# A change to a kernel

A Trainium2 kernel in raw Bass. Each change is traced through the code before it is run; then its result is given, and at the end why.

## The inputs

From the reference program:

~~~python
kernel_name = 'mk_audio_tower_d1_tok_audfeat512_r4_428c8b'
~~~

The reference program's inputs, by name, type and shape:

~~~text
x: float32 [16, 512, 128]
L0_tok_W0: float32 [128, 1024]
L0_tok_b0: float32 [128]
L0_tok_pos0: float32 [1, 127, 128]
L0_tok_W1: float32 [128, 2048]
L0_tok_b1: float32 [128]
L0_tok_pos1: float32 [1, 63, 128]
L0_tok_W2: float32 [128, 4096]
L0_tok_b2: float32 [128]
L0_tok_pos2: float32 [1, 31, 128]
L0_tok_scale_emb: float32 [3, 128]
L0_attn_w_qkv: float32 [384, 128]
L0_attn_w_agg: float32 [128, 128]
L0_attn_b_agg: float32 [128]
L0_ffn_expert_weights: float32 [1024, 2]
L0_ffn_expert_indices: int32 [1024, 2]
L0_ffn_w1: float32 [8, 128, 512]
L0_ffn_w2: float32 [8, 512, 128]
~~~

## The kernel

This version passes the check below. Parts that the changes do not touch are left out, as marked.

~~~python
from contextlib import ExitStack
import concourse.bass as bass
from concourse import mybir
F32 = mybir.dt.float32
F32R = mybir.dt.float32r
I32 = mybir.dt.int32
U32 = mybir.dt.uint32
ALU = mybir.AluOpType
ACT = mybir.ActivationFunctionType
AX_X = mybir.AxisListType.X
P = 128
BATCH, CTX = 16, 512
# ... lines 13 to 15 left out
N = sum(N_SCALE)
N0, N1 = P, N - P
TILE_N = (N0, N1)
NE = N + 1
NB = -(-N // 32)
# ... lines 21 to 24 left out
HEADS, DH = 8, 16
HALF = HEADS // 2
# ... lines 27 to 31 left out
FFN_B = -(-T_FFN // N)
FJ = 2 * FFN_B
COLS = FJ * TOP_K
def ffn_rows(b, t):
    return max(0, min(TILE_N[t], T_FFN - N * b - P * t))
# ... lines 37 to 41 left out
SPANS = (((0, N0),), ((0, 80), (80, N1)))
E0 = 7
ROUND_TILES = (3, 3, 3, 3, 3, 3, 3, 2)
ROUNDS = len(ROUND_TILES)
ROUND = max(ROUND_TILES)
TILES_BEFORE = [sum(ROUND_TILES[:n]) for n in range(ROUNDS + 1)]
assert TILES_BEFORE[-1] == N_TILES
WT_PARTS = ((0, 4), (4, 8), (8, 16), (16, 24), (24, 32), (32, 40), (40, 48), (48, 56))
X_SUBS = (2, 2)
X_PARTS = (tuple((0, 0, 256 * m, 256 * m + 256, ph, ph + 2) for m in range(2) for ph in (0, 2))
# ... lines 52 to 55 left out
UNITS = (*short(0, 0), (2, 0, ((0, 31, 0, 8),)), *short(0, 4), *short(1, 0), (2, 1, ((0, 31, 0, 8),)), *short(1, 4))
FIRST = 3
# ... lines 58 to 64 stand in the diff
C_TILE = C_LT + 64
C_SGN = C_TILE + N_TILES * EXPERTS
# ... lines 67 to 73 left out
def steps_of(u):
    scale, g, pieces = UNITS[u]
# ... lines 76 to 103 left out
def build(nc, x0, x1, wt, pos, bias, wqkv, wagg, bagg, consts, ew, ei, w1, w2, z0, out):
    with ExitStack() as ctx:
        def sb(name, shape, dt=F32):
            return ctx.enter_context(nc.sbuf_tensor(name, shape, dt))
        def sem(name):
            return ctx.enter_context(nc.semaphore(name))
# ... lines 110 to 113 left out
        wagg_sb = sb("wagg_sb", [P, P])
# ... lines 115 to 119 left out
        hb = sb("hb", [P, 4, 2, P])
# ... lines 121 to 128 left out
        q_hi = sb("q_hi", [P, 2, 2, NE], F32R)
        q_lo = sb("q_lo", [P, 2, 2, NE], F32R)
        k_a = sb("k_a", [P, 2, 2, NE], F32R)
        k_b = sb("k_b", [P, 2, 2, NE], F32R)
        v_aug = sb("v_aug", [P, 2, 2, HEADS, 32])
        nmax = sb("nmax", [P, 2, HALF, 32], F32R)
        probs = sb("probs", [P, 2, HALF, 2, NE])
        o_raw = sb("o_raw", [P, 2, NB, 32])
        warm = {ACT.Exp: sb("warm_exp", [P, 1]), ACT.Gelu: sb("warm_gelu", [P, 1])}
        o_tok = sb("o_tok", [P, 2, NB, 32])
        rden = sb("rden", [P, 2, NB])
        o_sb = sb("o_sb", [P, NB, 2, DH])
        o_T = sb("o_T", [P, NB * 32])
# ... lines 142 to 154 left out
        zero = sb("zero", [P, P])
# ... lines 156 to 165 left out
                nc.sbuf_tensor("ahead1", [P, 16 + COLS, EXPERTS], F32) as ahead1, \
# ... lines 167 to 171 left out
        h1k = sb("h1k", [P, FFN_B, 2, P])
        h1 = sb("h1", [P, 2, 2, P])
        def x_shape(g):
            return [P, X_SUBS[g], PHASES, CTX // PHASES, GROUP // X_SUBS[g]]
        with nc.sbuf_tensor("x_raw0", x_shape(0), F32) as x_raw0, \
                nc.sbuf_tensor("x_hi0", x_shape(0), F32R) as x_hi0, \
                nc.sbuf_tensor("x_raw1", x_shape(1), F32) as x_raw1, \
                nc.sbuf_tensor("x_hi1", x_shape(1), F32R) as x_hi1, \
                nc.sbuf_tensor("w_raw", [P, TAPS, P], F32) as w_raw, \
                nc.sbuf_tensor("w_hi", [P, TAPS, P], F32R) as w_hi:
            pass
        with nc.sbuf_tensor("x_lo0", x_shape(0), F32R) as x_lo0, \
                nc.sbuf_tensor("x_gap0", x_shape(0), F32), \
                nc.sbuf_tensor("x_lo1", x_shape(1), F32R) as x_lo1, \
                nc.sbuf_tensor("x_gap1", x_shape(1), F32), \
                nc.sbuf_tensor("w_lo", [P, TAPS, P], F32R) as w_lo:
# ... lines 188 to 191 left out
        w1_now = sb("w1_now", [P, ROUND, FFN])
        w2_now = sb("w2_now", [P, ROUND, FC, P])
        hidT = sb("hidT", [P, ROUND, FC, P])
        zsT = sb("zsT", [P, ROUND, P])
        y_sb = sb("y_sb", [P, 2, ROUND, P])
        g_sb = sb("g_sb", [P, FJ, TOP_K, P])
        nmaxT = sb("nmaxT", [P, NE], F32R)
        sel_r = sb("sel_r", [P, 2, P], F32R)
# ... lines 200 to 205 stand in the diff
        consts_in, small_in = sem("consts_in"), sem("small_in")
        wqkv_in, agg_in = sem("wqkv_in"), sem("agg_in")
# ... lines 208 to 212 left out
        pads_set, psum_set = sem("pads_set"), sem("psum_set")
# ... lines 214 to 221 left out
        z_ready, z_turned, zT_ready = sem("z_ready"), sem("z_turned"), sem("zT_ready")
        q_done, k_done, v_done = sem("q_done"), sem("k_done"), sem("v_done")
        q_hi_ready, q_ready = sem("q_hi_ready"), sem("q_ready")
        k_hi_ready, k_ready, v_ready = sem("k_hi_ready"), sem("k_ready"), sem("v_ready")
        k_b_ready, max_in = sem("k_b_ready"), sem("max_in")
        s1_done, max_ready = sem("s1_done"), sem("max_ready")
        max_half, max_placed, nmaxT_ready = sem("max_half"), sem("max_placed"), sem("nmaxT_ready")
        s2_done, probs_ready = sem("s2_done"), sem("probs_ready")
        pv_done, o_raw_ready, o_tok_ready = sem("pv_done"), sem("o_raw_ready"), sem("o_tok_ready")
        rden_ready, o_ready, oT_ready = sem("rden_ready"), sem("o_ready"), sem("oT_ready")
        agg_done, h1_ready = sem("agg_done"), sem("h1_ready")
# ... lines 233 to 239 left out
        y_in = [sem(f"y_in{t}") for t in range(2)]
        scattered = [sem(f"scattered{i}") for i in range(2)]
        zs_in, zs_turned, zsT_ready = sem("zs_in"), sem("zs_turned"), sem("zsT_ready")
# ... lines 243 to 249 stand in the diff
            def load_wt(n):
                lo, hi = WT_PARTS[n]
                sp.dma_start(w_raw[:, lo:hi], wt[:, lo:hi]).then_inc(wt_in[n], 16)
            def load_x(m):
                g, sub, lo, hi, p0, p1 = X_PARTS[m]
                ms = slice(lo // PHASES, hi // PHASES)
                sp.dma_start(x_raw[g][:, sub, p0:p1, ms], x_of[g][:, sub, p0:p1, ms]).then_inc(x_in[m], 16)
# ... lines 257 to 314 left out
            for c in range(BATCH + 1):
                n = c - E0
                if n == -1:
                    for i in range(2):
                        sp.wait_ge(scattered[i], 16 * TOP_K * len([b for b, t in FFN_TILES if b % 2 == i]))
# ... lines 320 to 322 left out
                if 0 <= n < ROUNDS - 2:
                    load_zs(n + 2)
                if c == BATCH - 1:
# ... lines 326 to 332 stand in the diff
                if c > FFN_B:
                    store_h1(c - 1)
            sp.wait_ge(final_out, 16 * sum(len(spans) for spans in SPANS))
            for i in range(2):
                sp.wait_ge(stored[i], 32 * len([b for b in range(FFN_B, BATCH) if b % 2 == i]))
        @block.gpsimd
        def _(pool):
            g = nc.gpsimd
            g.memset(zero[:], 0.0).then_inc(zero_set, 1)
# ... lines 342 to 381 left out
            def scatter(b, t, k):
                n, col = ffn_rows(b, t), table(b, t) * TOP_K + k
                g.indirect_dma_start(
                    z_dram, bass.IndirectOffsetOnAxis(ap=slot_u[0:n, col:col + 1], axis=0),
                    z2[0:n, b % 2, t, k, :], None).then_inc(scattered[b % 2], 16)
# ... lines 387 to 409 left out
            def fetch_w2(n):
                if not 0 <= n < ROUNDS:
                    return
                for i in range(ROUND_TILES[n]):
                    e = pool.value_load(te_i[0:1, TILES_BEFORE[n] + i:TILES_BEFORE[n] + i + 1],
                                        min_val=0, max_val=EXPERTS - 1)
                    if n:
# ... lines 417 to 429 stand in the diff
                if n == 0:
                    pool.wait_ge(w2_in, 16)
                fetch_w2(n)
                if 0 <= b < FFN_B:
                    two_rows(b)
                    if paced:
                        first_scores(c, 1)
                    scatter(b, 0, 0)
# ... lines 438 to 446 stand in the diff
                if n >= 0:
                    fetch_w1(n + 1, 0, 2)
                if 0 < n <= ROUNDS and paced:
# ... lines 450 to 453 left out
                if n >= 0:
                    fetch_w1(n + 1, 2, ROUND)
# ... lines 456 to 466 stand in the diff
            def h_copy(b):
# ... lines 468 to 471 left out
                s.copy(h_sb[:], m_ps[:, 1, 0:2 * P].rearrange("p (t d) -> p t d", t=2)).then_inc(h_ready, 1)
            def zT_copy(b):
                act.wait_ge(z_turned, b + 1)
                s.copy(zT[:], m_ps[:, 2, 0:N]).then_inc(zT_ready, 1)
            def q_high(b):
                act.wait_ge(q_done, b + 1)
                s.copy(q_hi[:, b % 2, :, 0:N],
                       m_ps[:, 0, 0:2 * N].rearrange("p (u n) -> p u n", u=2)).then_inc(q_hi_ready, 1)
            def k_high(b):
                act.wait_ge(k_done, b + 1)
                s.activation(k_a[:, b % 2, :, 0:N], m_ps[:, 1, 0:2 * N].rearrange("p (u n) -> p u n", u=2),
# ... lines 483 to 510 stand in the diff
                act.wait_ge(hid_done, TILES_BEFORE[n] + i + 1)
                s.activation(hidT[:, i].rearrange("p c s -> p (c s)"), e_ps[:] if i % 2 else m_ps[:, 1, :],
# ... lines 513 to 515 left out
            def hi_w(n):
                lo, hi = WT_PARTS[n]
                act.wait_ge(wt_in[n], 16)
                s.copy(w_hi[:, lo:hi], w_raw[:, lo:hi]).then_inc(w_hi_ready, 1)
            def hi_x(m):
                g, sub, lo, hi, p0, p1 = X_PARTS[m]
# ... lines 522 to 542 left out
            counts_copy()
# ... lines 544 to 560 stand in the diff
                gelu(n, 3)
                if experts:
                    load_table(ACT.Exp)
# ... lines 564 to 571 left out
                    hi_x(7)
# ... lines 573 to 586 stand in the diff
        def _(dve):
            v = nc.vector
            v.memset(m_ps[:], 0.0).then_inc(psum_set, 1)
            def hT_evac(u):
                scale, g, pieces = UNITS[u]
                bank = s_ps[:, u] if u < FIRST else e_ps
                dve.wait_ge(tok_done, u + 1)
                at = 0
                for i, (first, n, b0, nb) in enumerate(pieces):
# ... lines 596 to 605 left out
            def lo_w(n):
                lo, hi = WT_PARTS[n]
# ... lines 608 to 690 left out
            def k_low(b):
                dve.wait_ge(k_hi_ready, b + 1)
                v.scalar_tensor_tensor(out=k_a[:, b % 2, :, 0:N],
                                       in0=m_ps[:, 1, 0:2 * N].rearrange("p (u n) -> p u n", u=2),
                                       scalar=c_sb[:, C_LOW:C_LOW + 1], in1=k_a[:, b % 2, :, 0:N].bitcast(F32),
                                       op0=ALU.mult, op1=ALU.add).then_inc(k_ready, 1)
            def v_copy(b):
                dve.wait_ge(v_done, b + 1)
                if b < 2:
                    dve.wait_ge(pads_set, 2)
                v.tensor_copy(v_aug[:, b % 2, :, :, 0:DH],
# ... lines 702 to 713 stand in the diff
                dve.wait_ge(max_placed, b + 1)
                v.scalar_tensor_tensor(out=q_lo[:, b % 2, :, 0:N], in0=q_lo[:, b % 2, :, 0:N].bitcast(F32),
                                       scalar=c_sb[:, C_UP:C_UP + 1],
                                       in1=m_ps[:, 2, 0:N].unsqueeze(1).to_broadcast([P, 2, N]),
# ... lines 718 to 724 stand in the diff
                            o_raw[:].rearrange("p r j i -> p (r j i)")).then_inc(o_tok_ready, 1)
            def norm(b):
                dve.wait_ge(o_tok_ready, b + 1)
                v.reciprocal(rden[:], o_tok[:, :, :, DH]).then_inc(rden_ready, 1)
                dve.wait_ge(rden_ready, b + 1)
                v.tensor_tensor(o_sb[:].rearrange("p j r d -> p r j d"), o_tok[:, :, :, 0:DH],
                                rden[:].unsqueeze(3).to_broadcast([P, 2, NB, DH]), ALU.mult).then_inc(o_ready, 1)
                dve.wait_ge(o_ready, b + 1)
                if b:
                    dve.wait_ge(agg_done, b)
                v.transpose(o_T[:], o_sb[:].rearrange("p j r d -> p (j r d)")).then_inc(oT_ready, 1)
            def residual(b):
                dve.wait_ge(agg_done, b + 1)
                dve.wait_ge(hb_ready, b + 1)
                if b < FFN_B:
                    dst = h1k[:, b]
                else:
# ... lines 742 to 754 stand in the diff
                    v.tensor_tensor(o_sb[:, :, r, :], o_tok[:, r, :, 0:DH],
                                    rden[:, r].unsqueeze(2).to_broadcast([P, NB, DH]), ALU.mult).then_inc(o_ready, 1)
                dve.wait_ge(o_ready, b + 2)
                dve.wait_ge(agg_done, b)
# ... lines 759 to 768 stand in the diff
                for t in range(2):
                    v.bn_stats(stats2[:, t, :], h1k[:, b, t, :]).then_inc(stats2_ready, 1)
# ... lines 771 to 773 left out
            def ffn_z(b):
                dve.wait_ge(rstd2_ready, b + 1)
                if b >= 2:
                    dve.wait_ge(scattered[b % 2], 16 * TOP_K * 2 * (b // 2))
# ... lines 778 to 794 stand in the diff
                m = ROUND_TILES[n]
                dve.wait_ge(zs_turned, n + 1)
                v.tensor_copy(zsT[:, 0:m, :].rearrange("p i s -> p (i s)"), e_ps[:, 0:m * P]).then_inc(zsT_ready, 1)
                v.tensor_copy(slot_w[:, TILES_BEFORE[n]:TILES_BEFORE[n + 1]], zs[:, 0:m, WEIGHT]).then_inc(slot_w_ready, 1)
                v.tensor_copy(idx_u[:, TILES_BEFORE[n]:TILES_BEFORE[n + 1]], zs[:, 0:m, ID]).then_inc(idx_ready, 1)
            def y_evac(n):
                if not 0 <= n < ROUNDS:
                    return
                m = ROUND_TILES[n]
                dve.wait_ge(y_done, n + 1)
                if n >= 2:
                    dve.wait_ge(y_out[n % 2], 16 * sum(ROUND_TILES[n % 2:n:2]))
                dve.wait_ge(slot_w_ready, n + 1)
                v.tensor_tensor(y_sb[:, n % 2, 0:m, :], e_ps[:, 0:m * P].rearrange("p (i d) -> p i d", i=m),
                                slot_w[:, TILES_BEFORE[n]:TILES_BEFORE[n + 1]].unsqueeze(2).to_broadcast([P, m, P]),
                                ALU.mult).then_inc(y_ready, 1)
# ... lines 811 to 831 left out
            for c in range(-2, BATCH + 1):
                n = c - E0
                if (c - 1, 1) in UNIT_ENDS:
# ... lines 835 to 841 stand in the diff
                    lo_x(7)
                if 0 <= c - 2 < FFN_B:
# ... lines 844 to 854 stand in the diff
                if c == BATCH - 1:
                    nmaxT_copy(c)
                elif c >= 0:
                    take_max(c)
                if c - 1 >= 0:
                    turn(c - 1)
                if (c, 0) in UNIT_ENDS:
                    hT_evac(UNIT_ENDS[(c, 0)])
                if n >= 0:
                    zsT_evac(n + 1)
# ... lines 865 to 876 left out
                    ln_z(c + 2)
# ... lines 878 to 897 stand in the diff
        def _(pe):
            def tok(u, k, i, c):
                scale, g, pieces = UNITS[u]
                part = [n for n, (lo, hi) in enumerate(WT_PARTS) if lo == TAP_AT[scale] + c]
# ... lines 902 to 913 left out
                bank = s_ps[:, u] if u < FIRST else e_ps
                ms = slice(m0, m0 + (n - 1) * step + 1, step)
                if subs == 1:
                    dst = bank[:, at:at + n * nb].rearrange("p (n b) -> p n b", n=n)
                    src = x_part[:, s0, c % PHASES, ms, :]
                else:
                    dst = bank[:, at:at + n * nb].rearrange("p (s n b) -> p s n b", s=subs, n=n)
                    src = x_part[:, s0:s0 + subs, c % PHASES, ms, :]
                mm = pe.matmul(dst, w_part[:, t, :], src,
# ... lines 923 to 925 left out
            def tok_waits(u, k, i, c):
                scale, g, pieces = UNITS[u]
                taps = range(c, c + 2) if u == 0 else range(PATCHES[scale])
                if k == 0:
                    if i == 0 and u > FIRST:
                        pe.wait_ge(hT_ready, u)
                    pe.wait_ge(x_hi_ready, x_parts_for(scale, g, pieces[i], taps))
                elif k == 1:
                    pe.wait_ge(x_lo_ready, x_parts_for(scale, g, pieces[i], taps))
            def keep(much, done, count):
# ... lines 936 to 942 stand in the diff
                    u, k, i, c = left.pop(0)
# ... lines 944 to 962 left out
            def project_q(b):
                pe.wait_ge(zT_ready, b + 1)
                if b >= 2:
                    pe.wait_ge(o_raw_ready, b - 1)
                elif b == 1:
                    pe.wait_ge(v_ready, 1)
                for u in range(2):
                    mm = pe.matmul(m_ps[:, 0, u * N:(u + 1) * N], wqkv_sb[:, u, :], zT[:], start=True, stop=True)
                mm.then_inc(q_done, 1)
            def project_k(b):
# ... lines 973 to 976 left out
                for u in range(2):
                    mm = pe.matmul(m_ps[:, 1, u * N:(u + 1) * N], wqkv_sb[:, 2 + u, :], zT[:], start=True, stop=True)
                mm.then_inc(k_done, 1)
            def project_v(b):
                pe.wait_ge(q_ready, b + 1)
                pe.matmul(m_ps[:, 0, 0:P], zT[:, 0:N0], wqkv_sb[:, 4, :], start=True, stop=True)
                pe.matmul(m_ps[0:N1, 0, P:2 * P], zT[:, N0:N], wqkv_sb[:, 4, :], start=True,
# ... lines 984 to 992 stand in the diff
                if blk == 0:
# ... lines 994 to 996 left out
                    if b:
                        pe.wait_ge(probs_ready, 4 * b)
# ... lines 999 to 1001 left out
                else:
                    pe.wait_ge(max_ready, 4 * b + 2)
                for u in range(2):
# ... lines 1005 to 1062 stand in the diff
                    mm = pe.matmul(m_ps[:, 2, P * blk:P * blk + w], nmax[0:n, blk].rearrange("p t r -> p (t r)"),
                                   ident_r[0:n, 0:w], start=True, stop=True)
                mm.then_inc(max_placed, 1)
            def s2(b, blk):
                if blk == 0:
                    pe.wait_ge(max_ready, 4 * b + 4)
                else:
                    pe.wait_ge(probs_ready, 4 * b + 2)
                for u in range(2):
                    four(s_ps, k_a[:, b % 2], q_hi[:, b % 2], blk, u, u == 0, False)
                pe.wait_ge(max_in, b + 1)
                for u in range(2):
                    mm = four(s_ps, k_b[:, b % 2], q_lo[:, b % 2], blk, u, False, u == 1)
# ... lines 1076 to 1107 stand in the diff
                pe.wait_ge(zs_in, 16 * (n + 1))
                if n:
                    pe.wait_ge(hidT_ready, TILES_BEFORE[n - 1] + 2)
                else:
                    pe.wait_ge(hT_ready, len(UNITS))
                    pe.wait_ge(w2_in, 16)
                for i in range(ROUND_TILES[n]):
                    mm = pe.transpose(e_ps[:, i * P:(i + 1) * P], zs[:, i, 0:P], ident)
                mm.then_inc(zs_turned, 1)
# ... lines 1117 to 1132 left out
            def down(n, lo, hi):
                if not 0 <= n < ROUNDS:
                    return
                for i in range(lo, min(hi, ROUND_TILES[n])):
                    pe.wait_ge(w2_ready, TILES_BEFORE[n] + i + 1)
                    if i == 0:
                        pe.wait_ge(hidT_ready, TILES_BEFORE[n + 1])
                        pe.wait_ge(zsT_ready, min(n + 2, ROUNDS))
                    for c in range(FC):
                        mm = pe.matmul(e_ps[:, i * P:(i + 1) * P], hidT[:, i, c, :],
                                       w2_now[:, i, c, :],
                                       start=(c == 0), stop=(c == FC - 1))
                    if i == ROUND_TILES[n] - 1:
                        mm.then_inc(y_done, 1)
# ... lines 1147 to 1149 left out
            for u in range(FIRST):
                for s in steps_of(u):
                    if s[3] == 0 or u == 0 and s[3] % 2 == 0:
                        tok_waits(*s)
                        if u == 2 and s[1:3] == (2, 0):
# ... lines 1155 to 1157 left out
                            for i, at in enumerate((C_ONES, C_TRI)):
                                pe.matmul(s_ps[:, 3, i * cols:(i + 1) * cols], c_sb[:, at:at + P], oh,
                                          start=True, stop=True).then_inc(counted, 1)
                    tok(*s)
            pe.wait_ge(consts_r, 1)
            pe.wait_ge(psum_set, 1)
# ... lines 1164 to 1195 stand in the diff
                p1, p2, pm, p3, p4 = PLAN.get(c, (0, 0, 0, 0, 0))
                if here:
                    s1(c, 0)
                if ahead1:
# ... lines 1200 to 1217 stand in the diff
                    h_turn(c + 2)
                tok_some(p2)
                if here:
                    place_max(c)
                if n >= 0:
                    zs_turn(n + 1)
                tok_some(pm)
                if here:
                    s2(c, 0)
# ... lines 1227 to 1240 stand in the diff
    c[:, C_IDENT:C_IDENT + P] = np.eye(P)
    c[:, C_TRI:C_TRI + P] = np.triu(np.ones((P, P)), 1)
# ... lines 1243 to 1247 left out
    lower = np.arange(P) % 32 >= DH
# ... lines 1249 to 1302 left out
~~~

## The check

Each version is built for the chip and then run in the instruction-level simulator with its race detector on. The run must end, and the outputs must be finite and agree with the reference within bounds. A version can fail by a data race, a semaphore race, a deadlock, NaN or inf, wrong values, a read of memory that it has not written, or a refusal by the build. The simulator fills memory that was never written with NaN and refuses most reads of bytes that still belong to an earlier tile.

## Change 1, to the kernel above

~~~diff
--- before.py
+++ after.py
@@ -58,7 +58,9 @@
 UNIT_AT = {0: 0, 1: 127, 2: 190}
 PLAN = {-2: (6, 22, 0, 0, 0), -1: (4, 8, 0, 2, 6), 0: (18, 8, 0, 10, 12), 1: (4, 10, 4, 10, 20), 2: (4, 10, 4, 10, 20),
         3: (4, 10, 4, 10, 20), 4: (4, 10, 4, 10, 20), 5: (4, 10, 4, 10, 20), 6: (4, 10, 4, 10, 20)}
-KEEP = {BATCH - 1: 3, BATCH: 6}
+LAST_ZEROS = 6
+FIRSTS = (0, 1, 2, 0)
+SECOND = (1, 2, 0, 1)
 C_IDENT, C_TRI, C_ONES, C_IOTA = 0, P, 2 * P, 3 * P
 C_THR = C_IOTA + COLS * EXPERTS
 C_LT = C_THR + P
@@ -200,6 +202,8 @@
         s_ps = ctx.enter_context(nc.psum_tensor("s_ps", [P, 4, 512], F32))
         m_ps = ctx.enter_context(nc.psum_tensor("m_ps", [P, 3, 512], F32))
         e_ps = ctx.enter_context(nc.psum_tensor("e_ps", [P, 512], F32))
+        def pair_of(banks):
+            return m_ps[:, 1:3] if banks == 2 else s_ps[:, 2 * banks:2 * banks + 2]
         z_dram = nc.dram_tensor("z_slots", (N_TILES * P, ROW), F32, kind="Internal").ap()
         y_dram = nc.dram_tensor("y_rows", (T_FFN * TOP_K + N_TILES * P, P), F32, kind="Internal").ap()
         ident = c_sb[:, C_IDENT:C_IDENT + P]
@@ -243,7 +247,7 @@
         w1_ready, w2_ready, hid_done, hidT_ready = sem("w1_ready"), sem("w2_ready"), sem("hid_done"), sem("hidT_ready")
         y_done, y_ready = sem("y_done"), sem("y_ready")
         y_out = [sem(f"y_out{i}") for i in range(2)]
-        combined, final_out = sem("combined"), sem("final_out")
+        combined, final_out = [sem(f"combined{t}") for t in range(2)], sem("final_out")
         block = ctx.enter_context(nc.Block())
         @block.sync
         def _(sp):
@@ -326,7 +330,7 @@
                     load_y()
                 if c == BATCH:
                     for t in range(2):
-                        sp.wait_ge(combined, (2, 6)[t])
+                        sp.wait_ge(combined[t], (2, 4)[t])
                         for lo, hi in SPANS[t]:
                             sp.dma_start(out[0:FFN_B].rearrange("b n d -> n b d")[P * t + lo:P * t + hi],
                                          h1k[lo:hi, :, t, :]).then_inc(final_out, 16)
@@ -417,13 +421,20 @@
                         pool.wait_ge(y_done, n)
                     g.tensor_copy(w2_now[:, i].rearrange("p c d -> p (c d)"),
                                   w2_sb[:, bass.ds(e, 1), :, :].rearrange("p a c d -> p (a c d)")).then_inc(w2_ready, 1)
+            def combine(k):
+                pool.wait_ge(y_in[1], 16 * (len(SPANS[1]) + 1))
+                if k:
+                    pool.wait_ge(combined[1], 2)
+                for n, lo, hi in ((N1, 0, FFN_B - 1), (ffn_rows(FFN_B - 1, 1), FFN_B - 1, FFN_B)):
+                    g.tensor_tensor(h1k[0:n, lo:hi, 1, :], h1k[0:n, lo:hi, 1, :],
+                                    g_sb[0:n, FFN_B + lo:FFN_B + hi, k, :], ALU.add).then_inc(combined[1], 1)
             for c in range(-2, BATCH):
                 n, b = c - E0, c - 2
                 if n == 0:
                     pool.wait_ge(w1_in, 16)
                     pool.wait_ge(tok_done, len(UNITS))
                     fetch_w1(0, 0, ROUND)
-                paced = c < BATCH - 1 and b != FFN_B - 1
+                paced = c < BATCH - 1
                 if 0 <= b - 1 < FFN_B - 1:
                     first_scores(c, 0)
                     scatter(b - 1, 1, 1)
@@ -438,9 +449,8 @@
                     if paced:
                         second_scores(c, 0)
                     scatter(b, 0, 1)
-                    if not paced:
+                    if b == FFN_B - 1:
                         scatter(b, 1, 0)
-                        scatter(b, 1, 1)
                 if 0 < n <= ROUNDS and paced:
                     first_scores(c, 1)
                 scatter_y(n - 1, 0)
@@ -456,11 +466,13 @@
                 if 0 < n <= ROUNDS and paced:
                     second_scores(c, 1)
                 scatter_y(n - 1, 2)
-                if 0 <= b < FFN_B and paced:
+                if 0 <= b < FFN_B:
                     second_scores(c, 1)
-                    scatter(b, 1, 0)
+                    scatter(b, 1, 1 if b == FFN_B - 1 else 0)
                 if 0 <= c - 1 < FFN_B:
                     ffn_rstd(c - 1)
+            combine(0)
+            combine(1)
         @block.scalar
         def _(act):
             s = nc.scalar
@@ -483,28 +495,30 @@
                              ACT.Copy, scale=c_sb[:, C_SGN:C_SGN + 1]).then_inc(k_hi_ready, 1)
             def exps(b, blk):
                 n = TILE_N[blk]
-                if b < BATCH - 1:
-                    act.wait_ge(s2_done, 2 * b + blk + 1)
+                act.wait_ge(s2_done, 2 * b + blk + 1)
                 for f in range(2):
-                    if b == BATCH - 1:
-                        act.wait_ge(s2_done, 2 * b + 2 * blk + f + 1)
                     s.activation(probs[0:n, blk, 2 * f:2 * f + 2].rearrange("p t u n -> p t (u n)"),
                                  s_ps[0:n, 2 * f:2 * f + 2, 0:2 * NE], ACT.Exp,
                                  scale=DH ** -0.5).then_inc(probs_ready, 1)
             def half_nmaxT_copy(b):
                 act.wait_ge(max_placed, b + 1)
-                s.copy(nmaxT[0:64], m_ps[0:64, 2, 0:NE]).then_inc(max_half, 1)
+                s.copy(nmaxT[0:64], e_ps[0:64, 0:NE]).then_inc(max_half, 1)
             def o_raw_copy(b):
                 act.wait_ge(pv_done, b + 1)
                 if b:
                     act.wait_ge(o_tok_ready, b)
                 s.copy(o_raw[:].rearrange("p r j i -> p r (j i)")[:, :, 0:N],
                        m_ps[:, 0, 0:2 * N].rearrange("p (r n) -> p r n", r=2)).then_inc(o_raw_ready, 1)
-            def last_raw_copy(b):
-                act.wait_ge(o_tok_ready, b)
-                for r in range(2):
-                    act.wait_ge(pv_done, b + 1 + r)
-                    s.copy(o_raw[:, r].rearrange("p j i -> p (j i)")[:, 0:N], m_ps[:, r, 0:N]).then_inc(o_raw_ready, 1)
+            def last_v_copy(b):
+                act.wait_ge(v_done, b + 1)
+                s.copy(v_aug[:, b % 2, :, :, 0:DH],
+                       m_ps[:, 0, 0:2 * P].rearrange("p (t h d) -> p t h d", t=2, h=HEADS)).then_inc(v_ready, 1)
+            def last_exps(b):
+                for i, (banks, f, blk) in enumerate(zip(SECOND, (0, 0, 1, 1), (0, 1, 0, 1))):
+                    n = TILE_N[blk]
+                    act.wait_ge(s2_done, 2 * b + i + 1)
+                    s.activation(probs[0:n, blk, 2 * f:2 * f + 2].rearrange("p t u n -> p t (u n)"),
+                                 pair_of(banks)[0:n, :, 0:2 * NE], ACT.Exp, scale=DH ** -0.5).then_inc(probs_ready, 1)
             def gelu(n, i):
                 if not (0 <= n < ROUNDS and i < ROUND_TILES[n]):
                     return
@@ -544,17 +558,22 @@
             act.wait_ge(consts_in, 16)
             load_table(ACT.Exp)
             act.wait_ge(pads_set, 1)
-            for c in range(-2, BATCH + 1):
+            for c in range(-2, BATCH):
                 n = c - E0
                 experts = 0 <= n < ROUNDS
+                if c == BATCH - 1:
+                    half_nmaxT_copy(c)
+                    o_raw_copy(c - 1)
+                    last_exps(c)
+                    continue
                 if 0 <= c + 1 < BATCH:
                     zT_copy(c + 1)
+                if n == 0:
+                    o_raw_copy(c - 1)
                 if experts:
                     load_table(ACT.Gelu)
                 gelu(n, 0)
-                if c == BATCH:
-                    last_raw_copy(c - 1)
-                elif c - 1 >= 0:
+                if c - 1 >= 0 and n != 0:
                     o_raw_copy(c - 1)
                 gelu(n, 1)
                 gelu(n, 2)
@@ -573,14 +592,14 @@
                 if c == 0:
                     hi_x(8)
                     hi_x(9)
-                if c == BATCH - 1:
-                    half_nmaxT_copy(c)
                 if 0 <= c < BATCH:
                     exps(c, 0)
                 if 0 <= c + 1 < BATCH:
                     k_high(c + 1)
                 if 0 <= c < BATCH:
                     exps(c, 1)
+                if c == BATCH - 2:
+                    last_v_copy(c + 1)
             act.wait_ge(h1_ready, BATCH + 1)
             s.dma_start(out[BATCH - 1][N0:N, :], h1[0:N1, (BATCH - 1) % 2, 1, :]).then_inc(stored[(BATCH - 1) % 2], 16)
         @block.vector
@@ -702,12 +721,16 @@
                               m_ps[:, 0, 0:2 * P].rearrange("p (t h d) -> p t h d", t=2, h=HEADS)).then_inc(v_ready, 1)
             def maxima(b, blk):
                 n = TILE_N[blk]
-                if b < BATCH - 1:
-                    dve.wait_ge(s1_done, 2 * b + blk + 1)
+                dve.wait_ge(s1_done, 2 * b + blk + 1)
                 for f in range(2):
-                    if b == BATCH - 1:
-                        dve.wait_ge(s1_done, 2 * b + 2 * blk + f + 1)
                     src = s_ps[0:n, 2 * f:2 * f + 2, 0:2 * NE].rearrange("p t (u n) -> p t u n", u=2)[:, :, :, 0:N]
+                    v.tensor_reduce(nmax[0:n, blk, 2 * f:2 * f + 2, DH:DH + 2], src, AX_X, ALU.max,
+                                    negate=True).then_inc(max_ready, 1)
+            def last_maxima(b):
+                for i, (banks, f, blk) in enumerate(zip(FIRSTS, (0, 0, 1, 1), (0, 1, 0, 1))):
+                    n = TILE_N[blk]
+                    dve.wait_ge(s1_done, 2 * b + i + 1)
+                    src = pair_of(banks)[0:n, :, 0:2 * NE].rearrange("p t (u n) -> p t u n", u=2)[:, :, :, 0:N]
                     v.tensor_reduce(nmax[0:n, blk, 2 * f:2 * f + 2, DH:DH + 2], src, AX_X, ALU.max,
                                     negate=True).then_inc(max_ready, 1)
             def take_max(b):
@@ -718,7 +741,7 @@
                                        op0=ALU.mult, op1=ALU.add).then_inc(max_in, 1)
             def nmaxT_copy(b):
                 dve.wait_ge(max_placed, b + 2)
-                v.tensor_copy(nmaxT[64:P], m_ps[64:P, 2, 0:NE]).then_inc(nmaxT_ready, 1)
+                v.tensor_copy(nmaxT[64:P], e_ps[64:P, 0:NE]).then_inc(nmaxT_ready, 1)
             def turn(b):
                 dve.wait_ge(o_raw_ready, b + 1)
                 v.transpose(o_tok[:].rearrange("p r j i -> p (r j i)"),
@@ -742,13 +765,12 @@
                     dst = h1[:, b % 2]
                     if b - 2 >= FFN_B:
                         dve.wait_ge(stored[b % 2], 32 * ((b - FFN_B) // 2))
-                v.tensor_tensor(dst, m_ps[:, 2, 0:2 * P].rearrange("p (t d) -> p t d", t=2),
-                                hb[:, b % 4], ALU.add).then_inc(h1_ready, 1)
+                src = e_ps[:, 2 * P:4 * P] if b == BATCH - 2 else m_ps[:, 2, 0:2 * P]
+                v.tensor_tensor(dst, src.rearrange("p (t d) -> p t d", t=2), hb[:, b % 4], ALU.add).then_inc(h1_ready, 1)
             def last_norm(b):
                 for r in range(2):
-                    dve.wait_ge(o_raw_ready, b + 1 + r)
-                    v.transpose(o_tok[:, r].rearrange("p j i -> p (j i)"),
-                                o_raw[:, r].rearrange("p j i -> p (j i)")).then_inc(o_tok_ready, 1)
+                    dve.wait_ge(pv_done, b + 1 + r)
+                    v.transpose(o_tok[:, r].rearrange("p j i -> p (j i)"), m_ps[:, r, 0:32 * NB]).then_inc(o_tok_ready, 1)
                     dve.wait_ge(o_tok_ready, b + 1 + r)
                     v.reciprocal(rden[:, r], o_tok[:, r, :, DH]).then_inc(rden_ready, 1)
                     dve.wait_ge(rden_ready, b + 1 + r)
@@ -759,10 +781,10 @@
                 v.transpose(o_T[:], o_sb[:].rearrange("p j r d -> p (j r d)")).then_inc(oT_ready, 1)
             def last_residual(b):
                 dve.wait_ge(stored[b % 2], 32 * ((b - FFN_B) // 2))
-                for t, bank in enumerate((2, 0)):
+                for t in range(2):
                     n = TILE_N[t]
                     dve.wait_ge(agg_done, b + 1 + t)
-                    v.tensor_tensor(h1[0:n, b % 2, t, :], m_ps[0:n, bank, P * t:P * (t + 1)], hb[0:n, b % 4, t, :],
+                    v.tensor_tensor(h1[0:n, b % 2, t, :], s_ps[0:n, t, 0:P], hb[0:n, b % 4, t, :],
                                     ALU.add).then_inc(h1_ready, 1)
             def ffn_stats(b):
                 dve.wait_ge(h1_ready, b + 1)
@@ -778,17 +800,11 @@
                 for t in range(2):
                     v.tensor_scalar(z2[:, b % 2, t, 0, 0:P], h1k[:, b, t, :], mv2[:, t, 0:1], rstd2[:, t:t + 1],
                                     ALU.subtract, ALU.mult).then_inc(z2_ready, 1)
-            def combine(t, k):
-                dve.wait_ge(y_in[t], 16 * (len(SPANS[t]) + 1))
+            def combine(k):
+                dve.wait_ge(y_in[0], 16 * (len(SPANS[0]) + 1))
                 if k:
-                    dve.wait_ge(combined, 1 if t == 0 else 4)
-                g = g_sb[:, FFN_B * t:FFN_B * (t + 1)]
-                if t == 0:
-                    v.tensor_tensor(h1k[:, :, 0, :], h1k[:, :, 0, :], g[:, :, k, :], ALU.add).then_inc(combined, 1)
-                else:
-                    for n, lo, hi in ((N1, 0, FFN_B - 1), (ffn_rows(FFN_B - 1, 1), FFN_B - 1, FFN_B)):
-                        v.tensor_tensor(h1k[0:n, lo:hi, 1, :], h1k[0:n, lo:hi, 1, :], g[0:n, lo:hi, k, :],
-                                        ALU.add).then_inc(combined, 1)
+                    dve.wait_ge(combined[0], 1)
+                v.tensor_tensor(h1k[:, :, 0, :], h1k[:, :, 0, :], g_sb[:, 0:FFN_B, k, :], ALU.add).then_inc(combined[0], 1)
             def zsT_evac(n):
                 if not 0 <= n < ROUNDS:
                     return
@@ -835,7 +851,9 @@
                     hT_evac(UNIT_ENDS[(c - 1, 1)])
                 if n < ROUNDS:
                     y_evac(n - 1)
-                if 0 <= c < BATCH:
+                if c == BATCH - 1:
+                    last_maxima(c)
+                elif 0 <= c < BATCH:
                     maxima(c, 0)
                 if c == 0:
                     v_copy(0)
@@ -844,11 +862,9 @@
                     ffn_z(c - 2)
                 if n == 0:
                     zsT_evac(0)
-                if 0 <= c < BATCH:
+                if 0 <= c < BATCH - 1:
                     maxima(c, 1)
                 if c == BATCH:
-                    combine(1, 0)
-                    combine(1, 1)
                     last_norm(c - 1)
                     last_residual(c - 1)
                     continue
@@ -878,20 +894,21 @@
                 if c == -2:
                     route_tiles()
                     lo_x(6)
-                if n == ROUNDS - 1:
+                if n == 2:
                     v.tensor_copy(sel_r[:].rearrange("p u n -> p (u n)"), c_sb[:, C_SEL:C_UP]).then_inc(consts_r, 1)
-                    y_evac(n)
-                if 0 < c + 1 < BATCH:
+                if 0 < c + 1 < BATCH - 1:
                     v_copy(c + 1)
                 if c == 1:
                     lo_x(8)
                 if c == 2:
                     lo_x(9)
                 if c == BATCH - 1:
-                    combine(0, 0)
-                    combine(0, 1)
+                    combine(0)
+                    combine(1)
                 if c - 1 >= 0:
                     residual(c - 1)
+                if n == ROUNDS - 1:
+                    y_evac(n)
                 if 0 <= c - 1 < FFN_B:
                     ffn_stats(c - 1)
         @block.tensor
@@ -936,7 +953,7 @@
                 if much:
                     pe.wait_ge(done, count)
                 for _ in range(much):
-                    pe.matmul(e_ps[:, 0:P], zero[:], zero[:], start=True, stop=True)
+                    pe.matmul(m_ps[:, 2, 0:P], zero[:], zero[:], start=True, stop=True)
             left = list(LEFT)
             def tok_some(much):
                 for _ in range(much):
@@ -984,9 +1001,9 @@
                           stop=True).then_inc(v_done, 1)
             def four(dst, a, b, blk, u, start, stop, heads=range(HALF), rows=32):
                 n = TILE_N[blk]
-                for t in heads:
+                for i, t in enumerate(heads):
                     rs = slice(32 * t, 32 * t + rows)
-                    mm = pe.matmul(dst[0:n, t, u * NE:(u + 1) * NE], a[rs, u, P * blk:P * blk + n],
+                    mm = pe.matmul(dst[0:n, i, u * NE:(u + 1) * NE], a[rs, u, P * blk:P * blk + n],
                                    b[rs, u, :], start=start, stop=stop)
                 return mm
             def s1(b, blk):
@@ -1005,58 +1022,62 @@
                     four(s_ps, q_hi[:, b % 2], k_a[:, b % 2], blk, u, True, False)
                     mm = four(s_ps, q_lo[:, b % 2], k_b[:, b % 2], blk, u, False, True, rows=DH)
                 mm.then_inc(s1_done, 1)
-            def s1_pair(b, blk, f):
-                if blk:
-                    pe.wait_ge(max_ready, 4 * b + 1 + f)
-                elif f == 0:
+            def s1_pair(b, i):
+                f, blk = divmod(i, 2)
+                if i == 0:
                     pe.wait_ge(q_ready, b + 1)
                     pe.wait_ge(k_ready, b + 1)
                     pe.wait_ge(k_b_ready, b + 1)
+                    pe.wait_ge(probs_ready, 4 * b - 1)
+                elif i == 1:
                     pe.wait_ge(probs_ready, 4 * b)
-                heads = range(2 * f, 2 * f + 2)
+                elif i == 2:
+                    pe.wait_ge(h1_ready, b - 1)
+                else:
+                    pe.wait_ge(max_ready, 4 * b + 1)
+                heads, dst = range(2 * f, 2 * f + 2), pair_of(FIRSTS[i])
                 for u in range(2):
-                    four(s_ps, q_hi[:, b % 2], k_a[:, b % 2], blk, u, True, False, heads)
-                    mm = four(s_ps, q_lo[:, b % 2], k_b[:, b % 2], blk, u, False, True, heads, DH)
+                    four(dst, q_hi[:, b % 2], k_a[:, b % 2], blk, u, True, False, heads)
+                    mm = four(dst, q_lo[:, b % 2], k_b[:, b % 2], blk, u, False, True, heads, DH)
                 mm.then_inc(s1_done, 1)
             def place_pair(b, f):
-                pe.wait_ge(max_ready, 4 * b + 3 + f)
+                pe.wait_ge(max_ready, 4 * b + 2 + 2 * f)
                 if f == 0:
-                    pe.wait_ge(h1_ready, b - 1)
+                    pe.wait_ge(y_ready, ROUNDS)
                 for blk in range(2):
                     n = TILE_N[blk]
                     w = P if blk == 0 else NE - P
-                    mm = pe.matmul(m_ps[64 * f:64 * f + 64, 2, P * blk:P * blk + w],
+                    mm = pe.matmul(e_ps[64 * f:64 * f + 64, P * blk:P * blk + w],
                                    nmax[0:n, blk, 2 * f:2 * f + 2].rearrange("p t r -> p (t r)").bitcast(F32),
                                    ident[0:n, 0:w], start=True, stop=True)
                 mm.then_inc(max_placed, 1)
-            def s2_pair_products(b, blk, f):
-                if blk:
-                    pe.wait_ge(probs_ready, 4 * b + 1 + f)
+            def s2_pair_products(b, i):
+                f, blk = divmod(i, 2)
+                if i < 3:
+                    pe.wait_ge(max_ready, 4 * b + 2 + i)
                 else:
-                    pe.wait_ge(max_ready, 4 * b + 3 + f)
-                heads = range(2 * f, 2 * f + 2)
+                    pe.wait_ge(probs_ready, 4 * b + 1)
+                heads, dst = range(2 * f, 2 * f + 2), pair_of(SECOND[i])
                 for u in range(2):
-                    four(s_ps, k_a[:, b % 2], q_hi[:, b % 2], blk, u, u == 0, False, heads)
-                    four(s_ps, k_b[:, b % 2], q_lo[:, b % 2], blk, u, False, False, heads, DH)
-            def s2_pair_maxima(b, blk, f):
-                n = TILE_N[blk]
+                    four(dst, k_a[:, b % 2], q_hi[:, b % 2], blk, u, u == 0, False, heads)
+                    four(dst, k_b[:, b % 2], q_lo[:, b % 2], blk, u, False, False, heads, DH)
+            def s2_pair_maxima(b, i):
+                f, blk = divmod(i, 2)
+                n, dst = TILE_N[blk], pair_of(SECOND[i])
                 if f:
                     pe.wait_ge(nmaxT_ready, 1)
                 else:
                     pe.wait_ge(max_half, 1)
                 pe.wait_ge(consts_r, 2)
                 for u in range(2):
-                    for t in range(2 * f, 2 * f + 2):
-                        rs = slice(32 * t, 32 * t + 32)
-                        mm = pe.matmul(s_ps[0:n, t, u * NE:(u + 1) * NE], sel_r[rs, u, 0:n], nmaxT[rs, :],
+                    for t in range(2):
+                        rs = slice(32 * (2 * f + t), 32 * (2 * f + t) + 32)
+                        mm = pe.matmul(dst[0:n, t, u * NE:(u + 1) * NE], sel_r[rs, u, 0:n], nmaxT[rs, :],
                                        start=False, stop=(u == 1))
                 mm.then_inc(s2_done, 1)
             def place_max(b):
                 pe.wait_ge(max_ready, b * 4 + 4)
-                if b + 1 < BATCH:
-                    pe.wait_ge(zT_ready, b + 2)
-                else:
-                    pe.wait_ge(h1_ready, b - 1)
+                pe.wait_ge(zT_ready, b + 2)
                 for blk in range(2):
                     n = TILE_N[blk]
                     w = P if blk == 0 else NE - P
@@ -1076,32 +1097,44 @@
                 mm.then_inc(s2_done, 1)
             def pv(b, rs=range(2)):
                 pe.wait_ge(probs_ready, b * 4 + 4)
-                pe.wait_ge(v_ready, min(b + 2, BATCH))
+                pe.wait_ge(v_ready, b + 2)
                 for r in rs:
-                    bank = m_ps[:, r, 0:N] if b == BATCH - 1 else m_ps[:, 0, r * N:(r + 1) * N]
                     for blk in range(2):
                         n = TILE_N[blk]
                         for t in range(HALF):
-                            mm = pe.matmul(bank[32 * t:32 * t + 32, :], v_aug[0:n, b % 2, blk, HALF * r + t, :],
+                            mm = pe.matmul(m_ps[32 * t:32 * t + 32, 0, r * N:(r + 1) * N],
+                                           v_aug[0:n, b % 2, blk, HALF * r + t, :],
                                            probs[0:n, blk, t, r, 0:N], start=(blk == 0), stop=(blk == 1))
-                if rs[-1] == 1 or b == BATCH - 1:
+                if rs[-1] == 1:
                     mm.then_inc(pv_done, 1)
+            def last_pv(b, blk):
+                pe.wait_ge(probs_ready, b * 4 + 3 + blk)
+                if blk == 0:
+                    pe.wait_ge(v_ready, b + 1)
+                    pe.wait_ge(o_raw_ready, b)
+                n = TILE_N[blk]
+                for r in range(2):
+                    for t in range(HALF):
+                        mm = pe.matmul(m_ps[32 * t:32 * t + 32, r, 0:N], v_aug[0:n, b % 2, blk, HALF * r + t, :],
+                                       probs[0:n, blk, t, r, 0:N], start=(blk == 0), stop=(blk == 1))
+                    if blk:
+                        mm.then_inc(pv_done, 1)
             def aggregate(b):
                 pe.wait_ge(oT_ready, b + 1)
                 if b + 1 < BATCH - 1:
                     pe.wait_ge(max_in, b + 2)
+                    bank = m_ps[:, 2, 0:2 * P]
                 else:
+                    pe.wait_ge(max_half, 1)
                     pe.wait_ge(nmaxT_ready, 1)
-                pe.matmul(m_ps[:, 2, 0:P], o_T[:, 0:N0], wagg_sb[:], start=True, stop=True)
-                pe.matmul(m_ps[0:N1, 2, P:2 * P], o_T[:, N0:N], wagg_sb[:], start=True,
-                          stop=True).then_inc(agg_done, 1)
+                    bank = e_ps[:, 2 * P:4 * P]
+                pe.matmul(bank[:, 0:P], o_T[:, 0:N0], wagg_sb[:], start=True, stop=True)
+                pe.matmul(bank[0:N1, P:2 * P], o_T[:, N0:N], wagg_sb[:], start=True, stop=True).then_inc(agg_done, 1)
             def last_aggregate(b):
                 pe.wait_ge(oT_ready, b + 1)
-                pe.wait_ge(h1_ready, b)
-                pe.wait_ge(o_raw_ready, b + 1)
-                pe.matmul(m_ps[:, 2, 0:P], o_T[:, 0:N0], wagg_sb[:], start=True, stop=True).then_inc(agg_done, 1)
-                pe.matmul(m_ps[0:N1, 0, P:2 * P], o_T[:, N0:N], wagg_sb[:], start=True,
-                          stop=True).then_inc(agg_done, 1)
+                pe.wait_ge(probs_ready, 4 * b + 4)
+                pe.matmul(s_ps[:, 0, 0:P], o_T[:, 0:N0], wagg_sb[:], start=True, stop=True).then_inc(agg_done, 1)
+                pe.matmul(s_ps[0:N1, 1, 0:P], o_T[:, N0:N], wagg_sb[:], start=True, stop=True).then_inc(agg_done, 1)
             def zs_turn(n):
                 if not 0 <= n < ROUNDS:
                     return
@@ -1164,32 +1197,30 @@
             pe.wait_ge(wqkv_in, 16)
             pe.wait_ge(agg_in, 32)
             def last_cycle(b):
-                s1_pair(b, 0, 0)
-                s1_pair(b, 0, 1)
+                s1_pair(b, 0)
+                s1_pair(b, 1)
+                s1_pair(b, 2)
                 pv(b - 1, range(0, 1))
-                s1_pair(b, 1, 0)
+                s1_pair(b, 3)
+                place_pair(b, 0)
+                s2_pair_products(b, 0)
                 pv(b - 1, range(1, 2))
-                s1_pair(b, 1, 1)
-                place_pair(b, 0)
-                s2_pair_products(b, 0, 0)
-                s2_pair_maxima(b, 0, 0)
+                s2_pair_maxima(b, 0)
+                s2_pair_products(b, 1)
+                s2_pair_maxima(b, 1)
                 place_pair(b, 1)
-                s2_pair_products(b, 0, 1)
-                s2_pair_maxima(b, 0, 1)
-                for f in range(2):
-                    s2_pair_products(b, 1, f)
-                    s2_pair_maxima(b, 1, f)
+                s2_pair_products(b, 2)
+                s2_pair_maxima(b, 2)
+                s2_pair_products(b, 3)
+                s2_pair_maxima(b, 3)
                 aggregate(b - 1)
-            for c in range(-2, BATCH + 1):
+                last_pv(b, 0)
+                last_pv(b, 1)
+                keep(LAST_ZEROS, probs_ready, 4 * b + 4)
+                last_aggregate(b)
+            for c in range(-2, BATCH):
                 if c == BATCH - 1:
                     last_cycle(c)
-                    keep(KEEP[c], y_ready, ROUNDS)
-                    continue
-                if c == BATCH:
-                    pv(c - 1, range(0, 1))
-                    pv(c - 1, range(1, 2))
-                    keep(KEEP[c], y_ready, ROUNDS)
-                    last_aggregate(c - 1)
                     continue
                 n = c - E0
                 here, ahead1, ahead2, behind = 0 <= c < BATCH, 0 <= c + 1 < BATCH, c + 2 < BATCH, c - 1 >= 0
@@ -1200,18 +1231,19 @@
                     z_turn(c + 1)
                 if n > 0:
                     hidden(n, 0)
-                if n == 0:
-                    zs_turn(0)
                 if behind:
                     pv(c - 1)
                 tok_some(p1)
+                if n == 0:
+                    zs_turn(0)
                 if here:
                     s1(c, 1)
                 if n == 0:
+                    project_q(c + 1)
                     hidden(n, 0)
                 hidden(n, 1)
                 hidden(n, 2)
-                if ahead1:
+                if ahead1 and n != 0:
                     project_q(c + 1)
                 hidden(n, 3)
                 if ahead2:
@@ -1227,14 +1259,15 @@
                 if ahead1:
                     project_k(c + 1)
                 tok_some(p3)
-                down(n, 0, 2)
+                ahead_of = 1 if n == ROUNDS - 1 else 2
+                down(n, 0, ahead_of)
                 if here:
                     s2(c, 1)
                 if behind:
                     aggregate(c - 1)
                 if ahead1:
                     project_v(c + 1)
-                down(n, 2, ROUND)
+                down(n, ahead_of, ROUND)
                 tok_some(p4)
 def constants(np):
     c = np.zeros((P, C_END), np.float32)
~~~

### Trace

1. The diff, hunk by hunk.
 - Constants: KEEP goes; LAST_ZEROS=6, FIRSTS=(0,1,2,0), SECOND=(1,2,0,1) arrive.
 - PSUM: pair_of(0) = s_ps banks 0,1; pair_of(1) = s_ps 2,3; pair_of(2) = m_ps 1,2.
 - Semaphores: combined splits in two; SP waits 2 and 4.
 - Pool: combine(k) for t=1; the scatters of b=FFN_B-1 are re-paced.
 - ACT: whole-wait exps, half_nmaxT_copy from e_ps, last_v_copy, last_exps, loop ends at c=15, o_raw_copy earlier at n==0.
 - DVE: last_maxima, nmaxT_copy from e_ps, residual(14) from e_ps, last_norm straight from m_ps, last_residual from s_ps 0/1, combine for t=0 only, sel_r copy at n==2, y_evac(7) last.
 - PE: keep into m_ps 2, paired s1/s2 by index, place_pair into e_ps, last_pv, aggregate(14) in e_ps, last_aggregate in s_ps, project_q and zs_turn moved, down split at 1 for n=7.

2. Sizes. UNIT_AT and the 31-wide piece give N=127+63+31=221, so N1=93, NE=222, NB=7. `2 * NE` = 444 columns fits a 512-column bank. E0=7: n=0 is c=7, n=7 is c=14, and c=15 is last_cycle(15).

3. First scores at b=15. exps(14) brings probs_ready to 57..60. s1_pair(0) writes s_ps 0,1 after 59, which is exps(14,1) f=0 and their last reader. i=1 writes s_ps 2,3 after 60. i=2 writes m_ps 1,2 after `h1_ready, b - 1` = 14, the read of bank 2 by residual(13); bank 1's k readers are covered by k_ready 16 in i=0. i=3 rewrites s_ps 0,1 after max_ready 61, the maximum of i=0. Every bank has its reader waited for.

4. last_maxima waits s1_done 31..34 and raises max_ready 61..64 in the order (f,blk) = (0,0),(0,1),(1,0),(1,1). place_pair(0) needs both blocks of f=0: `4 * b + 2 + 2 * f` = 62. place_pair(1) waits 64. Both match.

5. Second scores. Products 0 (s_ps 2,3) wait 62, i=1's maximum; products 1 (m_ps 1,2) wait 63; products 2 (s_ps 0,1) wait 64; products 3 (s_ps 2,3) wait probs_ready 61, the exp of i=0. The u=0 product starts a bank and u=1 finds clear bits, so it overwrites and no open partial sum is cleared. Within a pair each head has its own bank, so the row tiles of one pair do not share one.

6. Is e_ps free for place_pair(0)? It waits y_ready 8, raised by y_evac(7), now after residual(13). y_evac(7) needs y_done 8, from down(7,1,ROUND) after project_v(15). project_v waits q_ready 16, and aggregate(13) before it waits oT_ready 14 and max_in 15, all served by DVE before y_evac(7). No cycle arises.

7. ACT at c=15: half_nmaxT_copy waits max_placed 16 (15 from place_max, one from place_pair(0)). pv(14) r=1 follows place_pair(0) on PE and needs nothing from ACT at c=15. s2_pair_maxima(0) waits max_half 1, which is already due. The later place_pair(1) writes partitions 64..127 after that wait, so it does not meet the ACT read. nmaxT_copy waits 17; maxima(2) waits nmaxT_ready. aggregate(14) into e_ps columns 256..511 waits for both copies.

8. v: DVE does v_copy 0..14, ACT the sixteenth. Could ACT's increment satisfy an earlier v_ready 15? It waits v_done 16, issued on PE after pv(13) has passed its wait, so no. v_aug slot 1 was last read by pv(13), also earlier on PE. pv(14) waits 16 before overwriting m_ps 0.

9. Last exps: probs is rewritten after o_raw_copy(14), which waited pv_done 15. s2_done 31..34 matches. last_pv blk 0 waits probs_ready 63, covering i=0 and i=2, plus `o_raw_ready, b` = 15 for bank 0; bank 1's reader is exp i=1 = 62. blk 1 waits 64. pv_done becomes 16 and 17.

10. last_norm waits 16, 17 and transposes `m_ps[:, r, 0:32 * NB]` = 224 columns, while last_pv writes 221. Who wrote 221..223? The whole tensor was memset, and later matmuls wrote it, so nothing is unwritten. In bank 0 they hold pv(14) for r=1, tokens 0..2, whose denominator row is positive.

11. In bank 1, partitions 16, 48 and 80 hold second scores of i=1: column 221 is the pad column of NE, and 222, 223 are real scores. nmaxT's pad is zero, because `ident[0:n, 0:w]` with n=93, w=94 has an empty last column. If q_hi and q_lo pads are zero, column 221 is exactly 0 and `v.reciprocal(rden[:, r]` gives inf for phantom token 221, then 0*inf in o_sb. The pads' fill is in left-out lines. aggregate reads `o_T[:, N0:N]`, columns 128..220, so the phantom token never reaches an output. This is a real risk of a non-finite intermediate, but not shown to be one, nor shown to be rejected.

12. Tail: last_aggregate writes s_ps 0 and 1 after probs_ready 64; last_residual waits agg_done 16 and 17. h1_ready ends at 17, what ACT waits for. keep writes m_ps 2 after 64, past exp i=1. oT_ready 16 and o_ready 17 count right.

13. combine: Pool touches h1k and g_sb in SBUF only, legal for it. Two instructions per k give 4, and k=1 waits 2, both increments of k=0. DVE's t=0 gives 2. The t halves are disjoint. load_y on SP does not depend on combine, as Pool's scatter_y(7) is issued before it.

14. Moves. At c=7 project_q(8) waits zT_ready 9 and o_raw_ready 7; ACT does zT_copy(8) and o_raw_copy(6) before gelu(0,0), so PE and ACT do not block each other. zs_turn(0) follows pv(6), and zsT_evac(0) follows maxima(7,0), whose s1(7,0) is earlier. sel_r at c=9 may alias the input staging, but DVE has evacuated every unit by then after tok_done. down(7,0,1) carries the i==0 waits and i=1 raises y_done. The scatter of (b,1,1) for b=FFN_B-1 now follows second_scores of its own cycle, still before SP's total can be met; the bodies of those waits are left out.

15. Weighing: every bank reuse, count and order on printed lines closes. The riskiest new access is the 224-column PSUM transpose; for the output it closes through `o_T[:, N0:N]`, though an inf in the phantom token remains possible. The forecast is a pass, with a non-finite intermediate as the main alternative.

Verdict before the run: it passes the check (chance of passing: 66 in 100).

### Result

The version produced NaN or inf.

~~~text
NonfiniteError: rden has 64 nonfinite elements, 0.4464285714285714%
~~~

## Trying a fix

Step 11 found it: last_norm's transpose takes columns 221 to 223, which last_pv leaves alone. Token 221's four zeros in bank 1 are 4 of the 896 elements of `rden[:, r]`, the message's 0.4464 percent; its count of 64 is sixteen times that. The repair must supply finite, nonzero pads.

~~~diff
--- before.py
+++ after.py
@@ -771,4 +771,6 @@
                 for r in range(2):
                     dve.wait_ge(pv_done, b + 1 + r)
+                    v.memset(m_ps[:, r, N:32 * NB], 1.0).then_inc(psum_set, 1)
+                    dve.wait_ge(psum_set, 2 + r)
                     v.transpose(o_tok[:, r].rearrange("p j i -> p (j i)"), m_ps[:, r, 0:32 * NB]).then_inc(o_tok_ready, 1)
                     dve.wait_ge(o_tok_ready, b + 1 + r)
~~~

The three pad columns become 1.0 in each bank after `pv_done`, so PE has finished that bank and, through `o_raw_ready` and `probs_ready`, ACT has finished reading it. `psum_set` stands at 1 before and reaches 2 and 3, ordering each transpose behind its memset. The risks are a left-out use of `psum_set` and a later fault in the reordered tail that the non-finite stop hid; neither shows on printed lines, so a pass is likelier. Chance of passing: 82 in 100.

The patched version passed the check.

The run confirms that 1.0 in the three columns removes the inf; the patched version was not run on a chip. The patch cures the fault. "must supply finite, nonzero pads" is too strong: leaving the phantom lanes out of the reciprocal and product should do too, though no run tried it. The zeros rest on an unprinted pad fill. By step 10 the pad columns of bank 0 hold finite values with a positive denominator row, so only bank 1 should need its memset; no run tried bank 1's alone.

## Why change 1 failed

The deciding rule, that a non-finite intermediate can fail even where no output reads it, comes from the message. Before the change, ACT copied only `0:N` into `o_raw`, and `last_norm` transposed that buffer, so scores never reached its pad columns.

On a chip (not run) the phantom token stays in its own column; `o_T[:, N0:N]` stops at 220, so the output is unharmed.

The trace in hindsight. Step 11 reached the place but did not decide it. It derived "column 221 is exactly 0 and `v.reciprocal(rden[:, r]` gives inf", then leaned on "the phantom token never reaches an output", although the check also fails for non-finite values on the way. It treated the pad fill as open. Yet `exps` reads all `2 * NE` columns of each bank, pad column included, in a passing kernel, so the pads are very likely finite; zero is the natural fill, and the maximum's pad was already shown to be zero. Step 15 then ranked the inf below a pass.

Step 10 asked only whether bank 1's columns had been written, not what value they hold. Step 11 also listed partitions 16, 48 and 80 and left out 112: `TILE_N[1]` is 93, so that row keeps the first scores of i=2, which cover 128 partitions. Its column 221 is a pad column too, and it makes the fourth zero.

To carry over. When a reciprocal's source moves from a buffer with its own pad columns to a reused PSUM bank, compute the value in every column read beyond the last write; an unused lane that becomes inf can fail this check once a later instruction reads it, even if no output does.
